# A change to a kernel

A Trainium2 kernel in raw Bass. Each change is traced through the code before it is run; then its result is given, and at the end why.

## The inputs

The reference program's inputs, by name, type and shape:

~~~text
x: float32 [12500, 256]
src: int32 [212500]
dst: int32 [212500]
edge_type_8: int32 [212500]
edge_weight: float32 [212500]
L0_gnn_weight: float32 [8, 8192]
L0_ffn_attention_mask: float32 [8, 1, 1, 512]
L0_ffn_wr: float32 [256, 1]
L0_ffn_br: float32 [1]
L0_ffn_w1: float32 [256, 1024]
L0_ffn_b1: float32 [1024]
L0_ffn_w2: float32 [1024, 256]
L0_ffn_b2: float32 [256]
L1_gnn_W: float32 [256, 256]
L1_gnn_att_src: float32 [4, 64]
L1_gnn_att_dst: float32 [4, 64]
L1_gnn_bias: float32 [256]
L1_ffn_Wg: float32 [256, 8]
L1_ffn_bg: float32 [8]
L1_ffn_W1: float32 [8, 256, 512]
L1_ffn_b1: float32 [8, 512]
L1_ffn_W2: float32 [8, 512, 256]
L1_ffn_b2: float32 [8, 256]
~~~

## The kernel

This version passes the check below. Parts that the changes do not touch are left out, as marked.

~~~python
from contextlib import ExitStack
import concourse.bass as bass
from concourse import mybir
F32 = mybir.dt.float32
I32 = mybir.dt.int32
ALU = mybir.AluOpType
ACT = mybir.ActivationFunctionType
AX = mybir.AxisListType
ds = bass.ds
P = 128
N = 12500
E = 212500
D = 256
HALVES = D // P
R = 8
# ... lines 16 to 22 left out
NP = NT * P
ROW = -(-(-(-E // P)) // P) * P
CHUNKS = ROW
# ... lines 26 to 31 left out
U = 16
GRP = 4
ITER = CHUNKS // U
PICKS = 8
PARTS = 8
# ... lines 37 to 40 left out
CAP = NP + 2 * P
TILES = 2 * NT + 2 * X
RING = 4
EXT = D + 2 * HEADS
# ... lines 45 to 51 stand in the diff
        step(2 * i, i, 0, 2)
        step(2 * i + 1, i, 1, 2)
    with eng.Fori(peel, pairs - 1) as i:
        step(2 * i, i, 0, 2)
# ... lines 56 to 61 left out
def gnn_kernel(nc, a, out):
# ... lines 63 to 74 left out
    with ctx:
# ... lines 76 to 83 left out
        def at(stack, name, shape, dt=F32):
            return stack.enter_context(nc.sbuf_tensor(name, shape, dt))
        def bank(stack, name, *shape, banks=1):
            t = stack.enter_context(nc.psum_tensor(name, [P, 512 * banks], F32))
            size = 1
            for n in shape:
                size *= n
            view = t[:, 0:size]
            return view.rearrange("p (a b) -> p a b", a=shape[0]) if len(shape) == 2 else view
        ident = at(ctx, "ident", [P, P])
        iota_i = at(ctx, "iota_i", [P, P], I32)
        window = at(ctx, "window", [P, P])
# ... lines 96 to 101 left out
        with nc.Block() as block:
# ... lines 103 to 112 left out
            def _(v):
                v.memset(ones[:, :], 1.0).then_inc(made_v, 1)
                v.wait_ge(made, 5)
                v.tensor_copy(window[:, :], iota_i[:, :]).then_inc(made_v, 1)
        end_stage()
        with ExitStack() as st:
# ... lines 119 to 127 left out
            psT = [bank(st, f"s1_psT{b}", HALVES, P) for b in range(2)]
            psO = [bank(st, f"s1_psO{k}", R * P, banks=2) for k in range(HALVES)]
            w_in, x_in = sem("s1_w_in"), [sem(f"s1_x_in{b}") for b in range(2)]
            stats_done, stats_seen, moments, rstd_step, normed = sem("s1_stats"), sem("s1_stats_seen"), sem("s1_moments"), sem("s1_rstd_step"), sem("s1_normed")
            turned, hT_ready = sem("s1_turned"), sem("s1_hT_ready")
            product = [sem(f"s1_product{k}") for k in range(HALVES)]
# ... lines 134 to 137 left out
            with nc.Block() as block:
# ... lines 139 to 158 left out
                def _(v):
                    def norm(t, i, b):
# ... lines 161 to 163 left out
                        v.sem_inc(stats_seen, 1)
# ... lines 165 to 168 left out
                    def evict(t, i, b):
                        v.wait_ge(product[0], t + 1)
                        wait_past(v, stored[b], 16 * i)
                        v.tensor_copy(rows[:, b, :, 0:P], psO[0][:, :].rearrange("p (r o) -> p r o", r=R)).then_inc(evicted[0], 1)
                    def step(t, i, b, left):
                        if left:
                            wait_past(v, turned, t)
# ... lines 176 to 180 left out
                def _(act):
                    def copy_hT(t, b):
                        act.wait_ge(turned, t + 1)
                        act.activation(hT[:, b, :, :], psT[b][:, :, :], ACT.Copy).then_inc(hT_ready, 1)
                    def step(t, i, b, left):
                        if left:
                            wait_past(act, product[1], t)
                            copy_hT(t + 1, 1 - b)
                        act.wait_ge(product[1], t + 1)
# ... lines 190 to 199 left out
                def _(pe):
                    def turn(t, b):
# ... lines 202 to 204 left out
                        mm.then_inc(turned, 1)
                    def step(t, i, b, left):
                        pe.wait_ge(hT_ready, t + 1)
                        for k in range(HALVES):
                            if left and k == 1:
                                turn(t + 1, 1 - b)
# ... lines 211 to 214 left out
                            mm.then_inc(product[k], 1)
                    pe.wait_ge(w_in, 16)
                    turn(0, 0)
# ... lines 218 to 223 left out
        with ExitStack() as st:
            first = at(st, "s2_first", [1, CHUNKS // 2 + 1], I32)
# ... lines 226 to 230 left out
            pick = at(st, "s2_pick", [P, PICKS, P])
            later = rows[:, SLOTS // 2:SLOTS, :].rearrange("p s d -> p (s d)").bitcast(I32)
            ends, chunk_first, source, odd = (later[:, k * CHUNKS:(k + 1) * CHUNKS] for k in range(4))
            part = [bank(st, f"s2_part{k}", HALVES, P) for k in range(PARTS)]
            edges_in, index_done, edges_done, pairs_done, cleared = sem("s2_edges_in"), sem("s2_index_done"), sem("s2_edges_done"), sem("s2_pairs_done"), sem("s2_cleared")
            staged_go, staged_done, gather_go = sem("s2_staged_go"), sem("s2_staged_done"), sem("s2_gather_go")
            GROUPS = SLOTS // GRP
            gathered = [sem(f"s2_gathered{g}") for g in range(GROUPS)]
            picked, product, added = sem("s2_picked"), sem("s2_product"), sem("s2_added")
            ROUNDS2 = CHUNKS // SLOTS
            with nc.Block() as block:
                @block.sync
                def _(sp):
# ... lines 244 to 248 left out
                    sp.dma_start(first[:, 1:CHUNKS // 2 + 1], a["dst_first"][0:1, 1:SPANS + 1]).then_inc(edges_in, 16)
                    sp.dma_start(weight[:, 0:CHUNKS], a["weight_chunk"]).then_inc(edges_in, 16)
                @block.scalar
                def _(act):
                    def stage(i, b):
                        act.sem_inc(staged_go, 1)
# ... lines 255 to 258 left out
                    with act.Fori(1, ROUNDS2) as i:
                        for b in range(2):
                            for g in range(b * GROUPS // 2, (b + 1) * GROUPS // 2):
                                act.wait_ge(gathered[g], 16 * GRP * i)
                            stage(i, b)
                @block.gpsimd
                def _(pool):
                    def gathers(i, g, first_pass):
                        if not first_pass:
                            pool.wait_ge(product, SLOTS * i - SLOTS + (g + 1) * GRP + 2)
                        pool.sem_inc(gather_go, 1)
                        for s in range(g * GRP, (g + 1) * GRP):
# ... lines 271 to 287 left out
                def _(pe):
                    pe.sem_inc(product, 2)
                    with pe.Fori(0, ROUNDS2) as i:
                        for s in range(SLOTS):
                            c = i * SLOTS + s
                            if s % GRP == 0:
                                pe.wait_ge(gathered[s // GRP], 16 * GRP * i + 16 * GRP)
                            pe.wait_ge(picked, c + 1)
                            pe.wait_ge(added, c + 1)
                            for k in range(HALVES):
                                mm = pe.matmul(part[s % PARTS][:, k, :], rows[:, s, k * P:(k + 1) * P], pick[:, s % PICKS, :],
                                               start=True, stop=True)
                            mm.then_inc(product, 1)
                @block.vector
                def _(v):
                    def matrix(c, s):
                        v.tensor_scalar(pick[:, s % PICKS, :], window[:, :], local[:, ds(c, 1)], weight[:, ds(c, 1)],
                                        ALU.is_equal, ALU.mult).then_inc(picked, 1)
                    def nodes(pair):
                        both = v.value_load(first[0:1, ds(pair, 1)], min_val=0, max_val=2 ** 31 - 1)
                        return [nc.s_assert_within(at_node, min_val=0, max_val=N,
                                                   skip_runtime_bounds_check_because="a destination, at most N")
                                for at_node in (both & 0xffff, both >> 16)]
                    def add(c, s, at_node):
                        v.wait_ge(product, c + 3)
                        v.wait_ge(added, c + PARTS)
                        v.tensor_tensor(sums[:, :, ds(at_node, P)], sums[:, :, ds(at_node, P)],
                                        part[s % PARTS][:, :, :], ALU.add).then_inc(added, 1)
                    v.memset(local[:, CHUNKS:CHUNKS + AHEAD], 0.0)
                    v.memset(weight[:, CHUNKS:CHUNKS + AHEAD], 0.0)
                    v.memset(first[:, 0:1], 0)
# ... lines 319 to 322 left out
                    pairs = first[:, 1:CHUNKS // 2 + 1]
# ... lines 324 to 326 left out
                    v.memset(sums[:, :, :], 0.0).then_inc(cleared, 1)
                    for k in range(PARTS - 2, PARTS):
                        v.memset(part[k][:, :, :], 0.0).then_inc(cleared, 1)
                    v.sem_inc(added, PARTS - 2)
                    v.sem_inc(edges_done, 1)
                    v.wait_ge(edges_done, 2)
                    v.wait_ge(pairs_done, 2)
                    v.wait_ge(cleared, 3)
                    for c in range(LOOK):
                        matrix(c, c)
                    with v.Fori(0, ITER) as i:
                        for s in range(U):
                            matrix(i * U + s + LOOK, s + LOOK)
                            if s % 2 == 0:
                                at_node = nodes(i * (U // 2) + s // 2)
                            add(i * U + s - 2, s - 2, at_node[s % 2])
                    at_node = nodes(CHUNKS // 2)
                    for s in range(2):
                        add(CHUNKS - 2 + s, s - 2, at_node[s])
        end_stage()
        with ExitStack() as st:
# ... lines 348 to 367 left out
            psX = [bank(st, f"s3_psX{b}", 2, D) for b in range(2)]
            psH = [bank(st, f"s3_psH{b}", 2, D) for b in range(2)]
            psP = [[bank(st, f"s3_psP{b}{j}", EXT) for j in range(2)] for b in range(2)]
# ... lines 371 to 374 left out
            turned, hT_ready, product, xp_done = sem("s3_turned"), sem("s3_hT_ready"), sem("s3_product"), sem("s3_xp_done")
# ... lines 376 to 378 left out
            with nc.Block() as block:
# ... lines 380 to 429 left out
                def _(act):
# ... lines 431 to 437 left out
                    def copy_hT(q):
                        act.wait_ge(turned, q + 1)
                        if q > 1:
                            act.wait_ge(product, q - 1)
                        act.activation(hT[:, q % 2, :, :, :].rearrange("p j k c -> p (j k c)"), psH[q % 2].rearrange("p j d -> p (j d)"), ACT.Copy).then_inc(hT_ready, 1)
                    def keep_xp(q, j):
                        act.wait_ge(product, q + 1)
# ... lines 445 to 466 left out
                def _(pe):
# ... lines 468 to 474 left out
                    def turn(q):
# ... lines 476 to 481 left out
                        mm.then_inc(turned, 1)
                    def project(q):
# ... lines 484 to 489 left out
                        mm.then_inc(product, 1)
# ... lines 491 to 493 left out
                    for q in range(PAIRS):
                        turn(q)
# ... lines 496 to 499 left out
                def _(v):
                    def add(q):
                        v.wait_ge(x_in[q % 3], 16 * (q // 3) + 16)
                        v.wait_ge(unturned, q + 1)
                        v.tensor_tensor(x1[:, q % 3, :, :], psX[q % 2], xt[:, q % 3, :, :], ALU.add).then_inc(x1_done, 1)
# ... lines 505 to 518 left out
                    def normalise(q, j):
                        v.wait_ge(rooted, q + 1)
                        if q > 2:
                            v.wait_ge(turned, q - 2)
# ... lines 523 to 590 left out
        with ExitStack() as st:
# ... lines 592 to 618 left out
            psC = bank(st, "s4_psC", 1)
            psU = bank(st, "s4_psU", NT)
            psA = bank(st, "s4_psA", NT)
            psT = bank(st, "s4_psT", P)
            psB = bank(st, "s4_psB", 1)
            psL = [bank(st, f"s4_psL{k}", 3, P + 2) for k in range(2)]
# ... lines 625 to 627 left out
            w_in, slots_made, marked, turned, prefixed, summed, hits, found, listed = (
                sem(f"s4_{n}") for n in ("w_in", "slots_made", "marked", "turned", "prefixed", "summed", "hits", "found", "listed"))
            spare_done, set_done = sem("s4_spare_done"), sem("s4_set_done")
            OPS = 9
            with nc.Block() as block:
# ... lines 633 to 652 left out
                def _(pe):
# ... lines 654 to 661 left out
                    pe.transpose(psT[0:NT, :], over[:, :], ident[:, :]).then_inc(turned, 1)
# ... lines 663 to 665 left out
                    for g, tiles in enumerate(TRIPLES):
                        if g > 1:
                            pe.wait_ge(listed, 3 * (g - 1))
                        for k, j in enumerate(tiles):
                            mm = pe.matmul(psL[g % 2][:, k, :], hit[0:NT, j * P:(j + 1) * P], table[0:NT, :], start=True, stop=True)
                        mm.then_inc(found, 1)
                @block.vector
                def _(v):
# ... lines 674 to 725 left out
                    v.sem_inc(marked, 1)
# ... lines 727 to 734 left out
                    v.wait_ge(turned, 1)
# ... lines 736 to 745 left out
                    for g, tiles in enumerate(TRIPLES):
# ... lines 747 to 749 left out
                        v.tensor_tensor(behind[:, b, 0:n], lane[:, of], psL[b][:, 0:n, P + 1], ALU.subtract).then_inc(listed, 1)
                        v.wait_ge(listed, 3 * g + 1)
                        v.tensor_tensor(below[:, b, 0:n, :], psL[b][:, 0:n, 0:P], behind[:, b, 0:n].unsqueeze(2).broadcast_to([P, n, P]),
# ... lines 753 to 756 left out
                        v.scalar_tensor_tensor(out=token[:, of], in0=psL[b][:, 0:n, P], scalar=float(P), in1=lower[:, b, 0:n],
                                               op0=ALU.mult, op1=ALU.add).then_inc(listed, 1)
                        v.sem_inc(listed, 1)
# ... lines 760 to 766 left out
        with ExitStack() as st:
# ... lines 768 to 782 left out
            psH = bank(st, "s5_psH", HALVES, P)
            psN = bank(st, "s5_psN", HALVES, P)
            psG = [bank(st, f"s5_psG{k}", 4, P) for k in range(2)]
            psY = bank(st, "s5_psY", D)
            psP = bank(st, "s5_psP", EXT)
            h_in, skip_in = ([sem(f"s5_{n}_in{b}") for b in range(2)] for n in ("h", "skip"))
            x2_out, xp_out = ([sem(f"s5_{n}_out{b}") for b in range(2)] for n in ("x2", "xp"))
            turned, hT_ready, logit_sum, logit_done = sem("s5_turned"), sem("s5_hT_ready"), sem("s5_logit_sum"), sem("s5_logit_done")
# ... lines 791 to 793 left out
            normed, n2_turned, n2T_ready, product, xp_done = (sem(f"s5_{n}") for n in ("normed", "n2_turned", "n2T_ready", "product", "xp_done"))
# ... lines 795 to 805 left out
            with nc.Block() as block:
                @block.gpsimd
                def _(pool):
# ... lines 809 to 827 left out
                    def step(t, b):
# ... lines 829 to 831 left out
                        if t + 2 < PARTED:
                            pool.wait_ge(turned, t + 1)
# ... lines 834 to 852 left out
                def _(act):
                    def copy_hT(t, b):
                        act.wait_ge(turned, t + 1)
# ... lines 856 to 859 left out
                    def keep_xp(t, i, b):
                        act.wait_ge(product, t + 1)
# ... lines 862 to 884 left out
                def _(pe):
                    def turn(t, i, b):
# ... lines 887 to 889 left out
                        mm.then_inc(turned, 1)
# ... lines 891 to 896 left out
                    def project(t, b):
# ... lines 898 to 901 left out
                        mm.then_inc(product, 1)
                    def step(t, i, b):
                        later = not isinstance(t, int) or t > 0
                        pe.wait_ge(hT_ready, t + 1)
                        for k in range(2):
                            wait_past(pe, active[k], t)
                            for c in range(4):
                                for half in range(HALVES):
                                    mm = pe.matmul(psG[k][:, c, :], w1[:, half, (4 * k + c) * P:(4 * k + c + 1) * P],
                                                   hT[:, b, half, :], start=(half == 0), stop=(half == HALVES - 1))
                            mm.then_inc(up_done[k], 1)
                        if not is_last(t, 1):
                            turn(t + 1, i + b, 1 - b)
# ... lines 915 to 924 left out
                    turn(0, 0, 0)
# ... lines 926 to 929 left out
                def _(v):
# ... lines 931 to 936 left out
                    def result(t, i, b):
# ... lines 938 to 943 left out
                        v.sem_inc(x2_go, 1)
# ... lines 945 to 949 left out
                        v.sem_inc(stats_seen, 1)
# ... lines 951 to 958 left out
                    by_parts(v, step)
        ffn_of.close()
        wp_of.close()
        end_stage()
# ... lines 963 to 969 stand in the diff
        of_head = at(edge_info, "s7_of_head", [P, P])
        begins = at(edge_info, "s7_begins", [P, 2])
        LATER, FIRST, WHOLE = range(3)
        with ExitStack() as st:
# ... lines 974 to 996 left out
            part = at(st, "s7_part", [P, 2])
            col_i = at(st, "s7_col_i", [P, P], I32)
            col_h = at(st, "s7_col_h", [P, P])
            psB = [bank(st, f"s7_psB{k}", P) for k in range(2)]
            psS = bank(st, "s7_psS", 1)
            psJ = bank(st, "s7_psJ", 3, BATCHES)
# ... lines 1003 to 1008 left out
            with nc.Block() as block:
# ... lines 1010 to 1042 left out
                def _(v):
                    count = [0]
                    def then(ins):
                        count[0] += 1
                        ins.then_inc(step_done, 1)
                        v.wait_ge(step_done, count[0])
# ... lines 1049 to 1066 left out
                    then(v.tensor_copy(start[:, :], psS[:, 0:1]))
                    then(v.tensor_tensor_scan(loops[:, :], goes_on[:, :], loop[:, :], start[:, 0:1], ALU.mult, ALU.add))
                    then(v.scalar_tensor_tensor(out=loops[:, :], in0=loops[:, :], scalar=1.0, in1=loop[:, :],
                                                op0=ALU.is_equal, op1=ALU.mult))
# ... lines 1071 to 1078 stand in the diff
                    then(v.tensor_scalar(part_i[:, 0:1], line_i[:, :], BATCH - 1, None, ALU.bitwise_and))
                    then(v.tensor_scalar(part_i[:, 1:2], line_i[:, :], BATCH.bit_length() - 1, None, ALU.logical_shift_right))
                    then(v.tensor_copy(part[:, :], part_i[:, :]))
                    then(v.tensor_scalar(col_i[:, :], col_i[:, :], BATCH.bit_length() - 1, None, ALU.logical_shift_right))
                    then(v.tensor_copy(col_h[:, :], col_i[:, :]))
                    then(v.tensor_scalar(in_batch[:, :], window[:, 0:BATCH], part[:, 0:1], None, ALU.is_equal))
                    then(v.tensor_scalar(of_head[:, :], col_h[:, :], part[:, 1:2], None, ALU.is_equal))
                    then(v.tensor_scalar(begins[:, 0:1], part[:, 0:1], 0.0, None, ALU.is_equal))
                    then(v.tensor_scalar(begins[:, 1:2], part[:, 0:1], 0.0, None, ALU.is_gt))
# ... lines 1088 to 1103 left out
        with ExitStack() as st:
            rows = at(st, "s8_rows", [P, 2 * BATCH, EXT])
            index = at(st, "s8_index", [P, 2, BATCH], I32)
            tail_index = at(st, "s8_tail_index", [P, KR], I32)
            edges = at(st, "s8_edges", [P, 2, 5 * P])
            whole_row = at(st, "s8_whole_row", [1, 2, P])
            tails = at(st, "s8_tails", [BATCHES, 2, P])
# ... lines 1111 to 1117 stand in the diff
            old_share = at(st, "s8_old_share", [P, 2, BATCH])
            to_node = at(st, "s8_to_node", [P, P])
            score = at(st, "s8_score", [P, P + 1])
            top = at(st, "s8_top", [P, P])
# ... lines 1122 to 1126 left out
            top_carried = at(st, "s8_top_carried", [P, 1])
            sum_before = at(st, "s8_sum_before", [P, 1])
            sum_carried = at(st, "s8_sum_carried", [P, 1])
            fades = at(st, "s8_fades", [P, 2])
# ... lines 1131 to 1141 stand in the diff
            index_in = [sem(f"s8_index_in{b}") for b in range(2)]
            edges_in = [sem(f"s8_edges_in{b}") for b in range(2)]
            gathered = [sem(f"s8_gathered{b}") for b in range(2)]
            cleared = sem("s8_cleared")
            rows_scaled, apart_done, picked, product, added = (sem(f"s8_{n}") for n in ("rows_scaled", "apart_done", "picked", "product", "added"))
# ... lines 1147 to 1154 left out
            with nc.Block() as block:
# ... lines 1156 to 1184 left out
                def _(pool):
# ... lines 1186 to 1188 left out
                    def gathers(i, b):
                        pool.wait_ge(index_in[b], 16 * i + 16)
                        for g in range(BATCH // GRP):
                            pool.wait_ge(rows_scaled, (2 * i + b - 2) * BATCH + (g + 1) * GRP)
                            pool.sem_inc(gather_go, 1)
                            for s in range(g * GRP, (g + 1) * GRP):
# ... lines 1195 to 1206 left out
                    with pool.Fori(1, BATCHES // 2) as i:
                        gathers(i, 0)
                        gathers(i, 1)
                @block.scalar
# ... lines 1211 to 1223 stand in the diff
                        act.activation(logits_now[:, :, :, :], rows[:, b * BATCH:(b + 1) * BATCH, D:EXT].rearrange("p s (k h) -> p k h s", k=2),
                                       ACT.Copy).then_inc(logits_taken, 1)
                    def exponents(n):
                        act.wait_ge(below_top, 2 * n + 2)
                        act.sem_inc(exp_go, 1)
                        act.activation(weight[:, :], score[:, :], ACT.Exp).then_inc(exp_done, 1)
                    def keep_shares(n, b):
                        act.wait_ge(shares_turned, n + 1)
                        act.activation(share[:, b, :], psW[:, 0:P], ACT.Copy).then_inc(share_ready, 1)
                        act.activation(old_share[:, b, :], psW[:, P:P + BATCH], ACT.Copy).then_inc(share_ready, 1)
                    def body(i, b, more=True, most=True):
                        n = 2 * i + b
                        for g in range(BATCH // GRP):
                            if most or g < BATCH // GRP - 2:
                                matrices(n * (BATCH // GRP) + g + 2, g % 2)
# ... lines 1239 to 1255 left out
                def _(pe):
                    def turn_logits(n):
                        pe.wait_ge(logits_taken, n + 1)
                        for k in range(2):
                            mm = pe.transpose(psL[:, k, :], logits_now[:, k, :, :].rearrange("p h s -> p (h s)"), ident[:, :])
                        mm.then_inc(logits_turned, 1)
                    def turn_top(n):
                        pe.wait_ge(chunk_top, n + 1)
                        pe.transpose(psR[0:1, 0, :], top[:, P - 1:P], ident[:, :]).then_inc(top_turned, 1)
                    def return_top(n):
                        pe.wait_ge(top_row_done, n + 1)
                        pe.sem_inc(return_go, 1)
                        pe.transpose(psC[:, TOPS, 0:1], top_row[0:1, 0:P], ident[0:1, 0:1])
                        pe.transpose(psC[:, TOPS, 1:2], top_row[0:1, BATCH:BATCH + P], ident[0:1, 0:1]).then_inc(top_returned, 1)
                    def turn_sum(n):
                        pe.wait_ge(chunk_sum, n + 1)
                        pe.transpose(psR[0:1, 0, :], total[:, P - 1:P], ident[:, :])
                        pe.wait_ge(faded, 2 * n + 2)
                        pe.transpose(psR[0:1, 1, :], fades[:, 0:1], ident[:, :]).then_inc(sum_turned, 1)
                    def return_sum(n):
                        pe.wait_ge(sum_row_done, n + 1)
                        pe.sem_inc(return_go, 1)
                        pe.transpose(psC[:, SUMS, 0:1], sum_row[0:1, 0:P], ident[0:1, 0:1])
                        pe.transpose(psC[:, SUMS, 1:2], sum_row[0:1, BATCH:BATCH + P], ident[0:1, 0:1]).then_inc(sum_returned, 1)
                    def turn_shares(n):
                        pe.wait_ge(shared, n + 1)
# ... lines 1282 to 1301 stand in the diff
                                turn_top(n + 1)
                            if more and s == 17:
                                return_top(n + 1)
                            if more and s == 22:
                                turn_sum(n + 1)
                            if more and s == 24:
# ... lines 1308 to 1314 stand in the diff
                    mm.then_inc(tails_turned, 1)
                    pe.wait_ge(borders_made, 2)
                    turn_logits(0)
                    turn_top(0)
# ... lines 1319 to 1328 left out
                def _(v):
# ... lines 1330 to 1333 left out
                    def own_logits(i, b):
# ... lines 1335 to 1337 left out
                        v.tensor_tensor(to_node[:, :], psL[:, 1, :], info(b, NEW), ALU.add).then_inc(own_logit, 1)
# ... lines 1339 to 1348 left out
                    def score_sums(n):
                        v.wait_ge(node_logit, n + 1)
                        v.tensor_tensor(score[:, 0:P], psL[:, 0, :], to_node[:, :], ALU.add).then_inc(score_sum, 1)
# ... lines 1352 to 1359 left out
                    def tops_across(n, b):
                        v.wait_ge(top_turned, n + 1)
                        v.tensor_tensor_scan(top_row[:, 1:P + 1], whole_row[0:1, b, :], psR[0:1, 0, :], -BIG, ALU.add, ALU.max).then_inc(top_row_done, 1)
# ... lines 1363 to 1389 left out
                    def keep_fades(n):
                        v.wait_ge(sum_turned, n + 1)
                        v.tensor_copy(fade_row[:, :], psR[0:1, 1, :]).then_inc(fade_kept, 1)
                    def sums_across(n):
                        v.wait_ge(fade_kept, n + 1)
                        v.tensor_tensor_scan(sum_row[:, 1:P + 1], fade_row[:, :], psR[0:1, 0, :], 0.0, ALU.mult, ALU.add).then_inc(sum_row_done, 1)
# ... lines 1396 to 1414 left out
                    def scale(n, b, s):
                        if s == 0:
                            v.wait_ge(share_ready, 2 * n + 2)
                        v.tensor_tensor(scaled[:, s % SCALED, :].rearrange("p (k h j) -> p k h j", k=HALVES, h=HEADS),
                                        rows[:, b * BATCH + s, 0:D].rearrange("p (k h j) -> p k h j", k=HALVES, h=HEADS),
                                        share[:, b, s::BATCH].unsqueeze(1).unsqueeze(3).broadcast_to([P, HALVES, HEADS, CH // HALVES]),
                                        ALU.mult).then_inc(rows_scaled, 1)
                    def nodes(pair):
                        both = v.value_load(first[0:1, ds(pair, 1)], min_val=0, max_val=2 ** 31 - 1)
                        return [nc.s_assert_within(at_node, min_val=0, max_val=N,
# ... lines 1425 to 1434 stand in the diff
                            scale(n, b, s)
                            if more:
                                if s == 12:
                                    bring_top(n + 1)
# ... lines 1439 to 1457 left out
                                if s == 27:
                                    node_sums(n + 1, 1 - b)
                                if s == 28:
                                    shares(n + 1)
# ... lines 1462 to 1468 stand in the diff
                                if s == 13:
                                    logits_ahead(n + 1, 1 - b)
                                if s == 14:
                                    score_sums(n + 1)
# ... lines 1473 to 1481 left out
                                if s == 24:
                                    sums_across(n + 1)
                                if s == 26:
                                    running_sums(n + 1, 1 - b)
# ... lines 1486 to 1499 stand in the diff
                    v.tensor_copy(tails_by_head[:, 1, :].rearrange("b (h s) -> b h s", h=HEADS),
                                  tails[:, 1, :].rearrange("b (s h) -> b h s", h=HEADS)).then_inc(tails_cut, 1)
                    v.wait_ge(tails_turned, 1)
# ... lines 1503 to 1509 stand in the diff
                    logits_ahead(0, 0)
                    logits_back(0, 0)
                    score_sums(0)
                    scores(0)
# ... lines 1514 to 1530 left out
                    old_shares(0)
                    with v.Fori(0, BATCHES // 2 - 1) as i:
                        body(i, 0)
# ... lines 1534 to 1542 stand in the diff
        w2 = at(ctx, "exp_w2", [P, X, H1 // P * D])
        b2 = at(ctx, "exp_b2", [P, X, D])
        tile_row = at(ctx, "tile_row", [1, TILES], I32)
        tile_exp = at(ctx, "tile_exp", [1, TILES], I32)
# ... lines 1547 to 1550 left out
        with ExitStack() as st:
# ... lines 1552 to 1557 left out
            part = at(st, "s9_part", [P, 2, D])
# ... lines 1559 to 1582 left out
            psX = [bank(st, f"s9_psX{b}", D) for b in range(2)]
            psC = [bank(st, f"s9_psC{b}", 2 * X) for b in range(2)]
            psH = [bank(st, f"s9_psH{b}", HALVES, P) for b in range(2)]
            psR = [bank(st, f"s9_psR{b}", X) for b in range(2)]
# ... lines 1587 to 1590 left out
            normed, turned, hT_ready, scored, gated = (sem(f"s9_{n}") for n in ("normed", "turned", "hT_ready", "scored", "gated"))
# ... lines 1592 to 1595 left out
            with nc.Block() as block:
# ... lines 1597 to 1618 left out
                def _(pool):
# ... lines 1620 to 1628 left out
                    def order(t, b):
                        pool.wait_ge(compared, 2 * t + 2)
                        pool.sem_inc(order_go, 1)
# ... lines 1632 to 1634 left out
                    def scatter(t, b):
                        pool.wait_ge(moved_done, 3 * t + 3)
                        pool.sem_inc(scatter_go, 1)
# ... lines 1638 to 1654 left out
                def _(act):
                    def hold(t, b):
                        act.sem_inc(held_go, 1)
# ... lines 1658 to 1664 left out
                    def step(t, i, b, left):
# ... lines 1666 to 1670 left out
                        act.wait_ge(turned, t + 1)
# ... lines 1672 to 1675 left out
                        act.sem_inc(kept_go, 1)
# ... lines 1677 to 1679 left out
                    def move(t, i, b):
# ... lines 1681 to 1683 left out
                        act.sem_inc(kept_go, 1)
# ... lines 1685 to 1690 left out
                    for b in range(2):
                        act.activation(moved[:, b, D + 1:EXT], window[:, 0:EXT - D - 1], ACT.Copy)
# ... lines 1693 to 1697 left out
                def _(pe):
# ... lines 1699 to 1707 left out
                    def step(t, i, b, left):
# ... lines 1709 to 1715 left out
                        mm.then_inc(turned, 1)
                        pe.wait_ge(hT_ready, t + 1)
                        wait_past(pe, gated, t - 1)
                        for k in range(HALVES):
                            mm = pe.matmul(psR[b], hT[:, b, k, :], wg[:, k, :], start=(k == 0), stop=(k == HALVES - 1))
# ... lines 1721 to 1731 left out
                def _(v):
# ... lines 1733 to 1737 left out
                    def positive(t, i, b):
                        v.wait_ge(x_in[b], 16 * i + 16)
                        v.wait_ge(z_done, t + 1)
                        v.scalar_tensor_tensor(out=part[:, b, :], in0=z[:, b, :], scalar=0.0, in1=x2[:, b, :],
                                               op0=ALU.max, op1=ALU.add).then_inc(part_done, 1)
                    def residual(t, i, b):
# ... lines 1744 to 1746 left out
                        v.scalar_tensor_tensor(out=x3[:, b, :], in0=below[:, b, :], scalar=-1.0, in1=part[:, b, :],
# ... lines 1748 to 1751 left out
                    def moment(t, b):
                        v.wait_ge(stats_done, t + 1)
                        v.sem_inc(stats_seen, 1)
                        v.bn_aggr(mv[:, b, :], stat[:, b, :]).then_inc(moments, 1)
                    def normalise(t, b):
                        v.wait_ge(rstd_step, 2 * t + 2)
                        wait_past(v, turned, t - 1)
# ... lines 1759 to 1761 left out
                    def score(t, b):
                        v.wait_ge(scored, t + 1)
                        v.tensor_tensor(gate[:, b, :], psR[b], bg[:, :], ALU.add).then_inc(gated, 1)
# ... lines 1765 to 1770 left out
                    def choose(t, b):
                        v.wait_ge(ordered, 2 * t + 2)
                        v.sem_inc(rank_go, 1)
# ... lines 1774 to 1792 left out
                    def note(t, b):
                        v.wait_ge(place_step, 4 * t + 4)
                        v.sem_inc(noted_go, 1)
# ... lines 1796 to 1897 left out
                    def then(ins):
                        steps[0] += 1
                        ins.then_inc(step_done, 1)
                        v.wait_ge(step_done, steps[0])
# ... lines 1902 to 1937 left out
        with ExitStack() as st:
# ... lines 1939 to 1946 left out
            psH = [bank(st, f"s11_psH{b}", HALVES, P) for b in range(2)]
            psG = [bank(st, f"s11_psG{b}", H1 // P, P) for b in range(2)]
            psY = [bank(st, f"s11_psY{b}", D) for b in range(2)]
# ... lines 1950 to 1953 left out
            turned, hT_ready, up_done, active, down_done, y_done = (sem(f"s11_{n}") for n in ("turned", "hT_ready", "up_done", "active", "down_done", "y_done"))
# ... lines 1955 to 1962 left out
            def copy_out(eng, k):
                for b in range(2):
                    eng.wait_ge(y_out[b], 16 * (TILES // 2))
                half = slice(k * (NP // 2), (k + 1) * (NP // 2))
                eng.dma_start(out[half, :].rearrange("(q r) d -> q (r d)", r=16),
                              sums_out[half, :].rearrange("(q r) d -> q (r d)", r=16)).then_inc(copied, 16)
# ... lines 1969 to 1971 left out
            with nc.Block() as block:
                @block.sync
                def _(sp):
# ... lines 1975 to 1979 left out
                    for t in range(2):
                        sp.wait_ge(turned, t + 1)
# ... lines 1982 to 1988 left out
                def _(pool):
                    def add_to_out(t, i, s):
                        pool.wait_ge(ids_kept, t + 1)
                        wait_past(pool, y_out[s % 2], i * 32 + s // 2 * 16)
                        pool.sem_inc(out_go, 1)
# ... lines 1994 to 2004 left out
                def _(act):
                    def copy_hT(t, b):
                        act.wait_ge(turned, t + 1)
                        wait_past(act, up_done, t - 1)
                        act.activation(hT[:, b, :, :], psH[b], ACT.Copy).then_inc(hT_ready, 1)
                    def second_weights(t, b):
                        e = expert(act, t)
                        wait_past(act, down_done, t - 1)
                        act.sem_inc(w2_go, 1)
# ... lines 2014 to 2035 left out
                def _(pe):
                    def turn(t, i, b, s):
# ... lines 2038 to 2041 left out
                        mm.then_inc(turned, 1)
# ... lines 2043 to 2060 left out
                    def step(t, i, b, left, s, r):
                        if left:
                            up(t + 1, 1 - b)
                        if left == 2:
                            turn(t + 2, i + 1, b, (s + 2) % RING)
                        down(t, b)
                    turn(0, 0, 0, 0)
                    turn(1, 0, 1, 1)
# ... lines 2069 to 2071 left out
                def _(v):
                    def first_weights(t, b):
# ... lines 2074 to 2076 left out
                        v.sem_inc(w1_go, 1)
# ... lines 2078 to 2153 left out
~~~

## The check

Each version is built for the chip and then run in the instruction-level simulator with its race detector on. The run must end, and the outputs must be finite and agree with the reference within bounds. A version can fail by a data race, a semaphore race, a deadlock, NaN or inf, wrong values, a read of memory that it has not written, or a refusal by the build. The simulator fills memory that was never written with NaN and refuses most reads of bytes that still belong to an earlier tile.

## Change 1, to the kernel above

~~~diff
--- before.py
+++ after.py
@@ -45,7 +45,8 @@
 BATCH = 32
 BATCHES = CHUNKS // BATCH
 LANDED = 16 * BATCH
-SCALED = 4
+SCALED = 8
+BEHIND = 4
 CUT, GOES, BACK, NEW, TIMES = range(5)
 def by_tiles(eng, step, pairs=PAIRS, peel=1):
     for i in range(peel):
@@ -963,7 +964,7 @@
         sums = at(ctx, "sums8", [P, HALVES, NP + P])
         edge_info = ExitStack()
         local = at(edge_info, "s7_local", [P, CHUNKS])
-        first = at(edge_info, "s7_first", [1, CHUNKS // 2 + 1], I32)
+        first = at(edge_info, "s7_first", [1, (CHUNKS + BEHIND) // 2], I32)
         joins = at(edge_info, "s7_joins", [P, 3, BATCHES])
         apart_rows = at(edge_info, "s7_apart_rows", [BATCHES, BATCH])
         in_batch = at(edge_info, "s7_in_batch", [P, BATCH])
@@ -1071,8 +1072,8 @@
                     v.tensor_scalar(edges[:, :, TIMES, :], tiled(loops), 1.0, None, ALU.add).then_inc(edges_made, 1)
                     v.wait_ge(chunks_in, 96)
                     v.tensor_tensor(local[:, :], chunk_first[:, :], chunk_ends[:, :], ALU.subtract)
-                    upper = first[:, 1:CHUNKS // 2 + 1]
-                    then(v.memset(first[:, 0:1], 0))
+                    upper = first[:, BEHIND // 2:(CHUNKS + BEHIND) // 2]
+                    then(v.memset(first[:, 0:BEHIND // 2], 0))
                     then(v.tensor_scalar(upper, alone[:, 1:CHUNKS:2], 16, None, ALU.logical_shift_left))
                     then(v.tensor_tensor(upper, upper, alone[:, 0:CHUNKS:2], ALU.bitwise_or))
                     v.wait_ge(made7, 2)
@@ -1111,7 +1112,6 @@
             tails_by_head = at(st, "s8_tails_by_head", [BATCHES, 2, P])
             logits_now = at(st, "s8_logits_now", [P, 2, HEADS, BATCH])
             borders = at(st, "s8_borders", [P, BATCHES, 2])
-            apart = at(st, "s8_apart", [P, 2 * GRP, P])
             pick = at(st, "s8_pick", [P, 2 * GRP, P])
             scaled = at(st, "s8_scaled", [P, SCALED, D])
             share = at(st, "s8_share", [P, 2, P])
@@ -1131,11 +1131,12 @@
             top_row = at(st, "s8_top_row", [1, P + BATCH])
             sum_row = at(st, "s8_sum_row", [1, P + BATCH])
             fade_row = at(st, "s8_fade_row", [1, P])
-            part = [bank(st, f"s8_part{k}", HALVES, P) for k in range(4)]
-            psL = bank(st, "s8_psL", 2, P)
-            psR = bank(st, "s8_psR", 2, P)
+            part = [bank(st, f"s8_part{k}", HALVES, P) for k in range(6)]
+            of_chunk = [k for turn in [6] * 9 + [5] * 2 for k in range(turn)]
+            turned = bank(st, "s8_turned", 4, P)
+            psL, psR = turned[:, 0:2, :], turned[:, 2:4, :]
+            psW = psR.rearrange("p k j -> p (k j)")[:, 0:P + BATCH]
             psC = bank(st, "s8_psC", 2, 2)
-            psW = bank(st, "s8_psW", P + BATCH)
             TOPS, SUMS = 0, 1
             tail_index_in, tail_in, tails_out, tails_in = sem("s8_tail_index_in"), sem("s8_tail_in"), sem("s8_tails_out"), sem("s8_tails_in")
             tails_cut, tails_turned, borders_made = sem("s8_tails_cut"), sem("s8_tails_turned"), sem("s8_borders_made")
@@ -1211,13 +1212,13 @@
                 def _(act):
                     def matrices(m, half, reused=True):
                         if reused:
-                            act.wait_ge(product, m * GRP - 2)
+                            act.wait_ge(product, m * GRP - 4 + BEHIND)
                         act.sem_inc(pick_go, 1)
                         for j in range(GRP):
-                            act.activation(apart[:, half * GRP + j, :], window[:, :], ACT.Abs,
+                            act.activation(pick[:, half * GRP + j, :], window[:, :], ACT.Abs,
                                            bias=local[:, ds(m * GRP + j, 1)]).then_inc(apart_done, 1)
                         act.wait_ge(apart_done, m * GRP + GRP)
-                        act.activation(pick[:, half * GRP:(half + 1) * GRP, :], apart[:, half * GRP:(half + 1) * GRP, :],
+                        act.activation(pick[:, half * GRP:(half + 1) * GRP, :], pick[:, half * GRP:(half + 1) * GRP, :],
                                        ACT.Relu, bias=ones[:, 0:1], scale=-1.0).then_inc(picked, 1)
                     def take_logits(i, b):
                         act.wait_ge(gathered[b], LANDED * i + LANDED)
@@ -1282,20 +1283,20 @@
                         pe.transpose(psW[:, 0:P], spare[:, :], ident[:, :])
                         pe.wait_ge(old_kept, n + 1)
                         pe.matmul(psW[:, P:P + BATCH], of_head[:, :], old_part[:, :], start=True, stop=True).then_inc(shares_turned, 1)
-                    def combine(n, s):
-                        c = n * BATCH + s
+                    def combine(n, s, b):
+                        c, c_in_body = n * BATCH + s, b * BATCH + s
                         pe.wait_ge(rows_scaled, c + 1)
                         if s % GRP == 0:
                             pe.wait_ge(picked, n * (BATCH // GRP) + s // GRP + 1)
-                        pe.wait_ge(added, c + 2)
+                        pe.wait_ge(added, c + 5)
                         for k in range(HALVES):
-                            mm = pe.matmul(part[s % 4][:, k, :], scaled[:, s % SCALED, k * P:(k + 1) * P], pick[:, s % (2 * GRP), :],
+                            mm = pe.matmul(part[of_chunk[c_in_body]][:, k, :], scaled[:, s % SCALED, k * P:(k + 1) * P], pick[:, s % (2 * GRP), :],
                                            start=True, stop=True)
                         mm.then_inc(product, 1)
                     def body(i, b, more=True):
                         n = 2 * i + b
                         for s in range(BATCH):
-                            combine(n, s)
+                            combine(n, s, b)
                             if more and s == 9:
                                 turn_logits(n + 1)
                             if more and s == 15:
@@ -1308,7 +1309,7 @@
                                 return_sum(n + 1)
                             if more and s == 28:
                                 turn_shares(n + 1)
-                    pe.sem_inc(product, 2)
+                    pe.sem_inc(product, BEHIND)
                     pe.wait_ge(tails_cut, 2)
                     for k in range(2):
                         mm = pe.transpose(psL[:, k, 0:BATCHES], tails_by_head[:, k, :], ident[0:BATCHES, 0:BATCHES])
@@ -1425,10 +1426,10 @@
                                                    skip_runtime_bounds_check_because="a destination, at most N")
                                 for at_node in (both & 0xffff, both >> 16)]
                     def add(c, at_node, s, b):
-                        v.wait_ge(product, c + 3)
-                        v.wait_ge(added, c + 5)
+                        v.wait_ge(product, c + BEHIND + 1)
+                        v.wait_ge(added, c + BEHIND + 5)
                         v.scalar_tensor_tensor(out=sums[:, :, ds(at_node, P)], in0=sums[:, :, ds(at_node, P)], scalar=old_share[:, b, s:s + 1],
-                                               in1=part[s % 4], op0=ALU.mult, op1=ALU.add).then_inc(added, 1)
+                                               in1=part[of_chunk[b * BATCH + s]], op0=ALU.mult, op1=ALU.add).then_inc(added, 1)
                     def body(i, b, more=True):
                         n = 2 * i + b
                         for s in range(BATCH):
@@ -1462,7 +1463,7 @@
                                     old_shares(n + 1)
                             if s % 2 == 0:
                                 at_node = nodes(n * (BATCH // 2) + s // 2)
-                            add(n * BATCH + s - 2, at_node[s % 2], (s - 2) % BATCH, b if s >= 2 else 1 - b)
+                            add(n * BATCH + s - BEHIND, at_node[s % 2], (s - BEHIND) % BATCH, b if s >= BEHIND else 1 - b)
                             if more:
                                 if s == 12:
                                     own_logits(i + b, 1 - b)
@@ -1486,14 +1487,14 @@
                                 if s == 27:
                                     inverses(n + 1)
                     v.memset(sums[:, :, :], 0.0).then_inc(cleared, 1)
-                    v.memset(part[2][:, :, :], 0.0).then_inc(cleared, 1)
-                    v.memset(part[3][:, :, :], 0.0).then_inc(cleared, 1)
+                    for k in range(1, 1 + BEHIND):
+                        v.memset(part[k][:, :, :], 0.0).then_inc(cleared, 1)
                     v.memset(old_share[:, 1, :], 0.0).then_inc(cleared, 1)
                     v.memset(top_row[:, :], 0.0).then_inc(cleared, 1)
                     v.memset(sum_row[:, :], 0.0).then_inc(cleared, 1)
                     v.memset(psC[:, TOPS, :], -BIG).then_inc(cleared, 1)
                     v.memset(psC[:, SUMS, :], 0.0).then_inc(cleared, 1)
-                    v.sem_inc(added, 3)
+                    v.sem_inc(added, 5)
                     v.wait_ge(tails_in, 32)
                     v.tensor_tensor(tails_by_head[:, 0, :].rearrange("b (h s) -> b h s", h=HEADS), tails[:, 0, :].rearrange("b (s h) -> b h s", h=HEADS),
                                     apart_rows[:, :].unsqueeze(1).broadcast_to([BATCHES, HEADS, BATCH]), ALU.add).then_inc(tails_cut, 1)
@@ -1503,7 +1504,7 @@
                     for k in range(2):
                         v.tensor_copy(borders[:, :, k], psL[:, k, 0:BATCHES]).then_inc(borders_made, 1)
                     v.wait_ge(borders_made, 2)
-                    v.wait_ge(cleared, 8)
+                    v.wait_ge(cleared, 6 + BEHIND)
                     bring_top(0)
                     own_logits(0, 0)
                     border_logits(0)
@@ -1534,9 +1535,10 @@
                         body(i, 1)
                     body(BATCHES // 2 - 1, 0)
                     body(BATCHES // 2 - 1, 1, more=False)
-                    at_node = nodes(CHUNKS // 2)
-                    for s in range(2):
-                        add(CHUNKS - 2 + s, at_node[s], BATCH - 2 + s, 1)
+                    for k in range(BEHIND // 2):
+                        at_node = nodes(CHUNKS // 2 + k)
+                        for s in range(2 * k, 2 * k + 2):
+                            add(CHUNKS - BEHIND + s, at_node[s % 2], BATCH - BEHIND + s, 1)
         edge_info.close()
         end_stage()
         w1_b1 = at(ctx, "exp_w1_b1", [P, X, HALVES * H1 + H1 // P])
~~~

### Trace

1. Hunks in the diff's order.
- `SCALED` goes 4 to 8 and `BEHIND = 4` is new; the ring of `scaled` changes.
- `first` becomes `[1, (CHUNKS + BEHIND) // 2]`.
- `upper` starts at `BEHIND // 2`, and the zero head becomes two pairs.
- `apart` is removed; its users write `pick`.
- `part` has six banks and `of_chunk` picks one; `psL`, `psR` and `psW` share the bank `turned`, with `psW` over `psR`.
- ACT `matrices`: the wait on `product` is rewritten, and Abs and Relu work in `pick`.
- PE `combine`: wait `added >= c + 5`, bank by `of_chunk`.
- PE start: `sem_inc(product, BEHIND)`.
- Vector `add`: new waits, new bank.
- Vector body: the lag goes 2 to 4.
- Vector start: four `part` banks cleared, `added` starts at 5.
- `cleared` wait becomes `6 + BEHIND`.
- The tail runs two `nodes` loads and four adds.

2. Sizes. E/P rounds up to 1661, so CHUNKS = 1664 and BATCHES = 52. PSUM: six `part`, one `turned` (4*128 = 512 fp32, exactly 2 KiB) and `psC` make 8 banks; before there were 4 + 4. SBUF: `scaled` grows 4 slots of 1 KiB, and `apart` frees 8 * 512 = 4 KiB, so the two cancel. `first` grows by 4 bytes per partition, hence no space sum is needed.

3. Does the node index still fit? `first` has 834 entries, and `upper` is 2..833, 832 pairs. Step s of batch n loads pair n*16 + s//2 and adds chunk n*32 + s - 4, whose own entry is (c//2) + 2 = n*16 + s//2. They agree. First trip: pairs 0 and 1 are zeros from `then(v.memset(first[:, 0:BEHIND // 2], 0))`. The tail reads pairs 832 and 833 for chunks 1660..1663, with shares 28..31 of buffer 1. All lie in bounds.

4. Bank table: `[6] * 9 + [5] * 2` gives 54 + 10 = 64 entries, one per chunk of a two-batch trip. Entries 54..58 and 59..63 are 0..4, and the next trip begins at 0. Reuse distance is 6 or 5. Peeled bodies at n = 50 and 51 keep b = 0 and 1, so parity holds.

5. Count `added`. It starts at 5 by `v.sem_inc(added, 5)`; add(-4) makes it 6, so after add(c) it is c + 10. add(c) waits c + 9, which is add(c-1). At c = -4 it waits 5: met. `combine` waits c + 5, which is add(c-5) finished. For distance 5 that is exactly the reader of the bank; distance 6 is looser. Middle case c = 59: bank 0, former user 54, wait 64 = 54 + 10. Case c = 64: bank 0, former user 59, wait 69 = 59 + 10. Both close.

6. Start. The dummy adds -4..-1 use entries 60..63, banks 1, 2, 3, 4; `for k in range(1, 1 + BEHIND)` clears exactly those. combine(0) writes bank 0, untouched by the vector. combine(1) writes bank 1 and needs `added` 6, add(-4) done. combine(5) writes bank 5, fresh. The dummies compute 0 * 0 + 0, since `old_share[:, 1, :]` and `sums` are cleared. `cleared` counts 1 + 4 + 5 = 10 = 6 + 4.

7. Count `product`. It starts at 4; add(c) waits c + 5, matmul c done. add(0) waits 5, one matmul. add(-4) waits 1, met by the single initial increment. In `matrices`, `m * GRP - 4 + BEHIND` is 4m, so 4m - 4 matmuls are done, through chunk 4m - 5. The same half of `pick` served group m-2, chunks 4m-8..4m-5. Closed.

8. Is `scaled` reused too early? scale(c) at step c follows add(c-5) in the vector stream, whose wait proves matmul c-5 done. Slot c % 8 was read by matmul c-8. Closed, and 32 is a multiple of 8, so both engines agree on the slot.

9. In-place `pick`. Could PE read Abs values? `pe.wait_ge(picked, ...)` stands at each group's first chunk and is raised only by Relu. Could Relu read early? `act.wait_ge(apart_done, m * GRP + GRP)` covers all four Abs. Could a later Abs overtake an older Relu? Its wait on `product` passes through PE's wait on that `picked`. Relu reads and writes the same elements in the same order. The first two groups run with no former user.

10. Overlap of `psW` with `psR`. `psW` covers columns 0..159 of `psR`: all of row 0 and 32 columns of row 1. Would `turn_shares(n+1)` destroy sums or fades unread? PE's earlier `return_sum` waited `sum_row_done`, raised by `sums_across`, which waited `fade_kept`, raised by the reader of row 1. Both reads are finished. Would the next `turn_top` overwrite `psW` before ACT reads it? `turn_top(n+2)` follows combine(n+1, 0), which waited on `rows_scaled`; that `scale` waited `share_ready >= 2(n+1) + 2`, both copies. Closed.

11. Sharing one bank also matters without overlapping bytes: the Trainium skill's PSUM page says two engines on one bank and quadrant collide, reads included. Take each PE write in turn.
- `turn_logits` at s = 9: ACT's `keep_shares` of the previous batch is done through `rows_scaled`; vector reads of `psR` ended before `sum_row_done`.
- `turn_top` at 15 against `score_sums` reading `psL`: it waits `chunk_top`, which comes from `top`, scanned from the scores. `own_logits` precedes the scores likewise. The bodies of `border_logits` and of the scan that raises `chunk_top` are left out.
- `turn_sum` at 22 against `tops_across`: `return_top` at 17 waited `top_row_done`. The vector waits `sum_turned`, on the second transpose, before reading.
- `turn_shares` at 28: no printed vector read of the bank is open; ACT waits `shares_turned`, on the later matmul.
- Prologue: the tails' transposes of `psL` are read before `borders_made` 2, on which PE waits.

Each transpose and matmul here is a group of its own, so a cleared written bit costs no partial sum.

12. Deadlock? Vector step c runs scale(c), then add(c-4), needing matmul c-4; PE's combine(c) needs scale(c) and add(c-5). Both dependencies point back. Compared with a lag of 2, the vector waits on an earlier matmul, so a PE stop at `turn_top` or `turn_shares` has more slack. The wait of ACT, counted in true matmuls, is unchanged.

13. Longer lag on `old_share`: batch n-1's last four adds run at s = 0..3 of body n. ACT rewrites that buffer in `keep_shares(n+1)` after `turn_shares(n+1)`, behind combine(n, 28), whose wait proves add(n*32 + 23). Closed.

14. Names. `turned` shadows the semaphore of stage 5; stage 9 rebinds it before use, and the printed lines of this stage use it only as the bank. Slicing and merging the contiguous rows of `psR` is regular; operands keep their partitions in dim 0. The vector's ops still have one PSUM input each.

15. Weighing. No fault was found. The riskiest new access is PE's `turn_top` into the bank that also holds `psW` and `psL`; `v.wait_ge(share_ready, 2 * n + 2)` closes `psW`, and the wait on `chunk_top` closes `psL`. The residual risk lies in left-out readers of that bank or left-out waits on `added` or `product`. The forecast is a pass.

Verdict before the run: it passes the check (chance of passing: 86 in 100).

### Result

The version passed the check. It also gave the right result on a Trainium2 chip.

## Why change 1 passed

A near version failed with a data race:

~~~text
PsumBankConflict: PSUM bank conflict (core 0): DVE READ(s8_part0) and the earlier PE WRITE(s8_part0) both use PSUM bank 0, partitions 0-31, and nothing orders them: the earlier instruction is PE instruction #6083 and engine DVE is only synchronized with PE instructions through #6081.
Prior Instruction I-10373 :  PE Matmult out=[dt.float32@s8_part0_set+384:[[512, 128], [1, 128]]] in=[dt.float32@s8_pick_set+128:[[1024, 128], [1, 128]], dt.float32@s8_scaled_set+384:[[2048, 128], [1, 128]]] start_tensor_calc=True stop_tensor_calc=True tile_size=(128, 128) tile_position=(0, 0)  update:S[s8_product]++1
[cut]
~~~

From that version to this one (the hunks that bear on the fault; 2 others are left out):

~~~diff
--- before.py
+++ after.py
@@ -1132,10 +1132,10 @@
             sum_row = at(st, "s8_sum_row", [1, P + BATCH])
             fade_row = at(st, "s8_fade_row", [1, P])
-            part_banks = [bank(st, f"s8_part{k}", 2 * HALVES, P) for k in range(4)]
-            part = [part_banks[k // 2][:, k % 2 * HALVES:(k % 2 + 1) * HALVES, :] for k in range(8)]
-            psL = bank(st, "s8_psL", 2, P)
-            psR = bank(st, "s8_psR", 2, P)
+            part = [bank(st, f"s8_part{k}", HALVES, P) for k in range(6)]
+            of_chunk = [k for turn in [6] * 9 + [5] * 2 for k in range(turn)]
+            turned = bank(st, "s8_turned", 4, P)
+            psL, psR = turned[:, 0:2, :], turned[:, 2:4, :]
+            psW = psR.rearrange("p k j -> p (k j)")[:, 0:P + BATCH]
             psC = bank(st, "s8_psC", 2, 2)
-            psW = bank(st, "s8_psW", P + BATCH)
             TOPS, SUMS = 0, 1
             tail_index_in, tail_in, tails_out, tails_in = sem("s8_tail_index_in"), sem("s8_tail_in"), sem("s8_tails_out"), sem("s8_tails_in")
@@ -1284,12 +1284,12 @@
                         pe.wait_ge(old_kept, n + 1)
                         pe.matmul(psW[:, P:P + BATCH], of_head[:, :], old_part[:, :], start=True, stop=True).then_inc(shares_turned, 1)
-                    def combine(n, s):
-                        c = n * BATCH + s
+                    def combine(n, s, b):
+                        c, c_in_body = n * BATCH + s, b * BATCH + s
                         pe.wait_ge(rows_scaled, c + 1)
                         if s % GRP == 0:
                             pe.wait_ge(picked, n * (BATCH // GRP) + s // GRP + 1)
-                        pe.wait_ge(added, c + 2)
+                        pe.wait_ge(added, c + 5)
                         for k in range(HALVES):
-                            mm = pe.matmul(part[s % 8][:, k, :], scaled[:, s % SCALED, k * P:(k + 1) * P], pick[:, s % (2 * GRP), :],
+                            mm = pe.matmul(part[of_chunk[c_in_body]][:, k, :], scaled[:, s % SCALED, k * P:(k + 1) * P], pick[:, s % (2 * GRP), :],
                                            start=True, stop=True)
                         mm.then_inc(product, 1)
@@ -1430,5 +1430,5 @@
                         v.wait_ge(added, c + BEHIND + 5)
                         v.scalar_tensor_tensor(out=sums[:, :, ds(at_node, P)], in0=sums[:, :, ds(at_node, P)], scalar=old_share[:, b, s:s + 1],
-                                               in1=part[s % 8], op0=ALU.mult, op1=ALU.add).then_inc(added, 1)
+                                               in1=part[of_chunk[b * BATCH + s]], op0=ALU.mult, op1=ALU.add).then_inc(added, 1)
                     def body(i, b, more=True):
                         n = 2 * i + b
~~~

The easiest place to break was the pairing of `part` bank and wait. `of_chunk` gives each chunk a whole bank, and `pe.wait_ge(added, c + 5)` holds `combine` until add(c-5) is done, since add(c) leaves `added` at c + 10. The shortest bank reuse is five chunks (59 to 64), so the last reader has always finished.

The near version kept eight half-bank slots in four banks, `part_banks[k // 2]`, with `part[s % 8]` and `pe.wait_ge(added, c + 2)`. That wait proves add(c-8), enough for the bytes of a slot, but the neighbouring chunk shares the bank. In the message the PE write at `s8_part0_set+384` is slot 1, second half (2 * 128 + 128); the `s8_scaled_set+384` and `s8_pick_set+128` operands are slot 1 too. The vector was synchronized through #6081, and #6083 is two later. The reader is likely the add of the slot 0 chunk, released by that chunk's own `product`.

The deciding rule is on the Trainium skill's PSUM page and in the message: two engines may not touch one bank and quadrant at once, disjoint columns included. No run of the near version on a chip is shown.

The trace in hindsight. Steps 4 to 6 decided it: bank table, the c + 10 count and the start values all recount correctly.

Step 4 is false in "Reuse distance is 6 or 5": bank 5 is used at entry 53 and next at 69, a distance of 16. The slack only grows, so step 5 stands.

Step 11 rested partly on left-out lines: the bodies of `border_logits` and of the scan raising `chunk_top`. Step 9's closing words on the first two groups rest on left-out calls of `matrices`. For the run made, the result leaves no conflict reported in the shared `turned` bank, and the chip gave the right result.

To carry over. When PSUM slots are repacked or given a deeper ring, count reuse per bank and not per slice: each access, read or write, must be ordered after the other engines' earlier accesses to any slice of that bank in the same quadrants.
